# A change to a kernel

A Trainium2 kernel in raw Bass. Each change is traced through the code before it is run; then its result is given, and at the end why.

## The inputs

The reference program's inputs, by name, type and shape:

~~~text
x: float32 [32, 64, 128]
ctx_1024: float32 [32, 64, 128]
g_xattn: float32 [1]
g_ffn: float32 [1]
L0_xattn_Wq: float32 [128, 128]
L0_xattn_bq: float32 [128]
L0_xattn_Wk: float32 [128, 128]
L0_xattn_bk: float32 [128]
L0_xattn_Wv: float32 [128, 128]
L0_xattn_bv: float32 [128]
L0_xattn_Wo: float32 [128, 128]
L0_xattn_bo: float32 [128]
L0_ffn_router_w: float32 [128, 8]
L0_ffn_expert_bias: float32 [8]
L0_ffn_w1: float32 [8, 128, 128]
L0_ffn_w2: float32 [8, 128, 128]
L0_ffn_w3: float32 [8, 128, 128]
L0_ffn_sw1: float32 [128, 128]
L0_ffn_sw2: float32 [128, 128]
L0_ffn_sw3: float32 [128, 128]
~~~

## The kernel

This version passes the check below. Parts that the changes do not touch are left out, as marked.

~~~python
from contextlib import ExitStack
import numpy as np
import concourse.bass as bass
from concourse import mybir
F32 = mybir.dt.float32
F32R = mybir.dt.float32r
I32 = mybir.dt.int32
ALU = mybir.AluOpType
ACT = mybir.ActivationFunctionType
AX_X = mybir.AxisListType.X
D = 128
HEADS, HD = 16, 8
SEQ = 64
CHUNK = 512
PAIRS = CHUNK // D
UNITS = 2 * PAIRS
UH = HEADS // 2
QUAD = 32
COLT = D // QUAD
EXPERTS = 8
ALL_E = EXPERTS + 1
EPS = 1e-5
# ... lines 23 to 30 stand in the diff
    c[:, C_ID:C_ID + D] = np.eye(D)
    c[p, C_EYE + p % QUAD] = 1.0
    for b in range(2):
        c[b * SEQ:b * SEQ + QUAD, C_NEG + b * SEQ:C_NEG + (b + 1) * SEQ] = -1.0
    den = c[:, C_DEN:C_DEN + 64].reshape(D, 2, 2, 2, HD)
    for b in range(2):
# ... lines 37 to 48 stand in the diff
    with ctx:
        def sb(name, shape, dt=F32):
            return ctx.enter_context(nc.sbuf_tensor(name, shape, dt))
        def bank(name):
# ... lines 53 to 72 stand in the diff
        bias_sum = sb("bias_sum", [D, D])
        bias_row = sb("bias_row", [D, D])
        ident = cst[:, C_ID:C_ID + D]
        eye = cst[:, C_EYE:C_EYE + QUAD]
        low = cst[:, C_LOW:C_LOW + 64]
        xc = sb("xc", [D, PAIRS, D])
        ctxT = sb("ctxT", [D, CHUNK])
        xn = sb("xn", [D, PAIRS, D])
        xnT = sb("xnT", [D, CHUNK])
        qT = sb("qT", [D, CHUNK])
        kT = sb("kT", [D, CHUNK])
        q_blk = sb("q_blk", [D, HEADS, CHUNK])
# ... lines 85 to 88 left out
        m_all = sb("m_all", [D, 16])
        m_exp = sb("m_exp", [D, 2, 512], F32R)
        P = sb("P", [D, 2, HEADS, SEQ])
        rden = sb("rden", [D, D])
# ... lines 93 to 99 stand in the diff
        cv = [sb(f"cv{n}", [D, PAIRS]) for n in range(2)]
        mean = [sb(f"mean{n}", [D, PAIRS]) for n in range(2)]
        neg_half = [sb(f"neg_half{n}", [D, PAIRS]) for n in range(2)]
# ... lines 103 to 107 left out
        lg = sb("lg", [D, PAIRS, EXPERTS])
        lmax = sb("lmax", [D, PAIRS])
        lexp = sb("lexp", [D, PAIRS, EXPERTS])
        lsum = sb("lsum", [D, PAIRS])
        score = sb("score", [D, PAIRS, EXPERTS])
        biased = sb("biased", [D, PAIRS, EXPERTS])
        above = sb("above", [D, PAIRS, EXPERTS, EXPERTS])
# ... lines 115 to 121 stand in the diff
        SC = [bank("SC0"), bank("SC1")]
        AV = bank("AV")
# ... lines 124 to 134 stand in the diff
        set_dve = sem("set_dve")
        tg_ready = sem("tg_ready")
        bias_mm = sem("bias_mm")
        bias_ready = sem("bias_ready")
# ... lines 139 to 145 left out
        k_mm = sem("k_mm")
        k_ready = sem("k_ready")
        v_mm = sem("v_mm")
        v_ready = sem("v_ready")
        q_mm = sem("q_mm")
        q_ready = sem("q_ready")
# ... lines 152 to 155 left out
        m_ready = sem("m_ready")
        mexp_ready = sem("mexp_ready")
        shift_mm = sem("shift_mm")
        p_ready = sem("p_ready")
        av_mm = sem("av_mm")
        rden_ready = sem("rden_ready")
        u_ready = sem("u_ready")
        wo_mm = sem("wo_mm")
# ... lines 164 to 170 stand in the diff
        lexp_ready = sem("lexp_ready")
        gate_step = sem("gate_step")
        a1_mm = sem("a1_mm")
        a3_mm = sem("a3_mm")
        th_ready = sem("th_ready")
        sl_ready = sem("sl_ready")
# ... lines 177 to 230 stand in the diff
            store(NCH - 2)
            store(NCH - 1)
            sp.wait_ge(acc_free, 16 * (NCH + 1))
# ... lines 234 to 246 stand in the diff
                at = NEWTON_STEPS * n
                for step in range(NEWTON):
                    wait(pool, s, at)
                    pool.tensor_tensor(t[:], y[:], y[:], ALU.mult).then_inc(s, 1)
                    pool.wait_ge(s, at + 1)
                    pool.tensor_tensor(t[:], t[:], v[:], ALU.mult).then_inc(s, 1)
                    pool.wait_ge(s, at + 2)
                    pool.tensor_tensor(t[:], t[:], three_halves[:], ALU.add).then_inc(s, 1)
                    pool.wait_ge(s, at + 3)
                    pool.tensor_tensor(y[:], y[:], t[:], ALU.mult).then_inc(s, 1)
                    at = at + 4
            def residual(n):
                pool.wait_ge(x_in, 16 * (n + 1))
# ... lines 260 to 296 stand in the diff
                    wait(act, av_mm, PAIRS * n + u // 2 - 1)
# ... lines 298 to 341 stand in the diff
                dve.bn_stats(st[k][:, t, :], src[:, t, :]).then_inc(ln_step[k], 1)
            def norm_seed(n, k):
                s, at = ln_step[k], LN_STEPS * n + PAIRS
                even, odd = st[k][:, :, 0:3], st[k][:, :, 3:6]
                dve.wait_ge(s, at)
                dve.tensor_tensor(dm[k][:], even[:, :, 1], odd[:, :, 1], ALU.subtract).then_inc(s, 1)
                dve.tensor_tensor(sm[k][:], even[:, :, 1], odd[:, :, 1], ALU.add).then_inc(s, 1)
                dve.tensor_tensor(cv[k][:], even[:, :, 2], odd[:, :, 2], ALU.add).then_inc(s, 1)
                dve.wait_ge(s, at + 1)
                dve.scalar_tensor_tensor(out=dm[k][:], in0=dm[k][:], scalar=0.25, in1=dm[k][:],
                                         op0=ALU.mult, op1=ALU.mult).then_inc(s, 1)
                dve.wait_ge(s, at + 2)
                dve.tensor_scalar(mean[k][:], sm[k][:], 0.5, None, ALU.mult).then_inc(s, 1)
                dve.wait_ge(s, at + 3)
                dve.tensor_scalar(cv[k][:], cv[k][:], 1.0 / D, EPS, ALU.mult, ALU.add).then_inc(s, 1)
                dve.wait_ge(s, at + 6)
                wait(dve, newton[k], NEWTON_STEPS * n)
                dve.tensor_tensor(var[k][:], cv[k][:], dm[k][:], ALU.add).then_inc(s, 1)
                dve.wait_ge(s, at + 7)
                dve.tensor_scalar(neg_half[k][:], var[k][:], -0.5, None, ALU.mult).then_inc(s, 1)
# ... lines 362 to 365 left out
                dve.tensor_scalar(rstd[k][:].bitcast(I32), half[k][:].bitcast(I32), -1.0, RSQRT_SEED,
                                  ALU.mult, ALU.add).then_inc(seeded[k], 1)
            def norm_apply(n, k, src, dst, done):
                dve.wait_ge(newton[k], NEWTON_STEPS * (n + 1))
                for t in range(PAIRS):
                    last = dve.tensor_scalar(dst[:, t, :], src[:, t, :], mean[k][:, t:t + 1], rstd[k][:, t:t + 1],
                                             ALU.subtract, ALU.mult)
                last.then_inc(done, 1)
            def x_stats(n):
                dve.wait_ge(x_in, 16 * (n + 1))
                for t in range(PAIRS):
                    norm_stats(n, 0, xc, t)
                norm_seed(n, 0)
# ... lines 379 to 387 stand in the diff
                        at = a * (QUAD + 2 * HD) + b * HD
                        last = dve.tensor_scalar(flat[:, :, at:at + HD], src[:, :, a, :],
                                                 cst[:, C_MASK + b:C_MASK + b + 1], None, ALU.mult)
                last.then_inc(v_ready, 1)
            def unit_max(n, u):
                at = UNITS * n + u
                dve.wait_ge(s_mm, at + 1)
                wait(dve, m_ready, at)
                dve.tensor_reduce(m_part[:], SC[u % 2][:].rearrange("p (k c) -> p k c", c=QUAD), AX_X, ALU.max,
                                  apply_transpose=True).then_inc(part_ready, 1)
                dve.wait_ge(part_ready, at + 1)
                for b in range(2):
                    last = dve.tensor_copy(m_other[b * SEQ:b * SEQ + QUAD, :],
                                           m_part[b * SEQ + QUAD:(b + 1) * SEQ, :])
                last.then_inc(other_ready, 1)
                dve.wait_ge(other_ready, at + 1)
                wait(dve, mexp_ready, at)
                dve.tensor_tensor(m_all[:], m_part[:], m_other[:], ALU.max).then_inc(m_ready, 1)
            def normalise(n, t):
                at = PAIRS * n + t
                dve.wait_ge(av_mm, at + 1)
                wait(dve, u_ready, at)
                dve.reciprocal(rden[:], AV[:, D:2 * D]).then_inc(rden_ready, 1)
                dve.wait_ge(rden_ready, at + 1)
                wait(dve, wo_mm, at)
                dve.tensor_tensor(U[:], AV[:, 0:D], rden[:], ALU.mult).then_inc(u_ready, 1)
            def residual(n, m, t):
                at = PAIRS * n + t
                dve.wait_ge(wo_mm, at + 1)
                if t == 0:
                    dve.wait_ge(xres_ready, n + 1)
                    wait(dve, x2n_ready, n)
                    if m is not None:
                        dve.wait_ge(acc_done, ALL_E * m + 1)
                dve.scalar_tensor_tensor(out=x2[:, t, :], in0=M1[:, t * D:(t + 1) * D], scalar=tg[:, 0:1],
                                         in1=xres[:, t, :], op0=ALU.mult, op1=ALU.add).then_inc(x2_ready, 1)
                dve.wait_ge(x2_ready, at + 1)
                norm_stats(n, 1, x2, t)
            def gates_of(n):
                s, at = gate_step, GATE_STEPS * n
                k = [0]
                def step(ins):
                    k[0] += 1
                    ins.then_inc(s, 1)
                    dve.wait_ge(s, at + k[0])
# ... lines 433 to 435 left out
                dve.tensor_copy(lg[:].rearrange("p t e -> p (t e)"), M1[:, 0:PAIRS * EXPERTS]).then_inc(lg_ready, 1)
                dve.wait_ge(lg_ready, n + 1)
                step(dve.tensor_reduce(lmax[:], lg[:], AX_X, ALU.max))
                dve.tensor_tensor(lg[:], lg[:], over(lmax), ALU.subtract).then_inc(ldiff_ready, 1)
                dve.wait_ge(lexp_ready, n + 1)
# ... lines 441 to 447 stand in the diff
                same = level[:].rearrange("p t e f -> p (t e) f")
                step(dve.tensor_tensor(above[:], other, by_expert(biased), ALU.is_gt))
                step(dve.tensor_tensor(level[:], other, by_expert(biased), ALU.is_ge))
                step(dve.tensor_tensor(level[:].rearrange("p t e f -> p t (e f)"),
                                       level[:].rearrange("p t e f -> p t (e f)"),
                                       low.unsqueeze(1).to_broadcast([D, PAIRS, EXPERTS * EXPERTS]), ALU.mult))
                step(dve.tensor_tensor(pairwise, pairwise, same, ALU.max))
                step(dve.tensor_reduce(rank[:].rearrange("p t e -> p (t e)"), pairwise, AX_X, ALU.add))
                step(dve.scalar_tensor_tensor(out=rank[:], in0=rank[:], scalar=1.5, in1=score[:],
                                              op0=ALU.is_lt, op1=ALU.mult))
                step(dve.tensor_scalar(gate[:], rank[:], tg[:, 1:2], None, ALU.mult))
# ... lines 459 to 480 stand in the diff
                    dve.wait_ge(acc_free, 16 * (n + 1))
                else:
# ... lines 483 to 572 stand in the diff
                    tok = slice(t * D + b * SEQ, t * D + (b + 1) * SEQ)
                    last = pe.matmul(SC[u % 2][b * SEQ:(b + 1) * SEQ, :], kT[:, tok], q_blk[:, hs:hs + UH, tok],
                                     start=True, stop=False, skip_group_check=True)
                last.then_inc(s_mm, 1)
            def shift(n, u):
                pe.wait_ge(mexp_ready, UNITS * n + u + 1)
                pe.matmul(SC[u % 2][:], negr[:], m_exp[:, u % 2, :], start=False, stop=True,
                          skip_group_check=True).then_inc(shift_mm, 1)
            def attention(n, t):
                pe.wait_ge(p_ready, UNITS * n + 2 * t + 2)
                pe.wait_ge(v_ready, n + 1)
                wait(pe, u_ready, PAIRS * n + t)
                for r in range(2):
                    for a in range(2):
                        for j in range(COLT):
                            hd = 4 * j + 2 * r + a
                            pe.matmul(AV[j * QUAD:(j + 1) * QUAD, r * SEQ:(r + 1) * SEQ], v_w[:, t, hd, :],
                                      P[:, t % 2, hd, :], start=(a == 0), stop=(a == 1), skip_group_check=True)
                for a in range(2):
                    for j in range(COLT):
                        den = cst[:, C_DEN + a * QUAD:C_DEN + (a + 1) * QUAD]
                        last = pe.matmul(AV[j * QUAD:(j + 1) * QUAD, D:2 * D], den,
                                         P[:, t % 2, 4 * j + a:4 * j + a + 3:2, :], start=(a == 0), stop=(a == 1),
                                         skip_group_check=True)
                last.then_inc(av_mm, 1)
            def project_out(n, t):
                at = PAIRS * n + t
                pe.wait_ge(u_ready, at + 1)
                if t == 0:
                    wait(pe, lg_ready, n)
                else:
                    pe.wait_ge(x2_ready, at)
                for r in range(2):
                    for b in range(2):
                        last = pe.matmul(M1[b * SEQ:(b + 1) * SEQ, t * D:(t + 1) * D], U[:, r * SEQ:(r + 1) * SEQ],
                                         wob[:, r, b, :], start=(r == 0), stop=(r == 1), skip_group_check=True)
                last.then_inc(wo_mm, 1)
            def turn_x2(n):
                pe.wait_ge(x2n_ready, n + 1)
                for t in range(PAIRS):
# ... lines 613 to 643 stand in the diff
                    if u:
                        shift(n, u - 1)
                    if m is not None:
                        up3(m, u)
                        if u:
                            down(m, u - 1)
                    if u % 2 == 0 and u:
                        attention(n, u // 2 - 1)
# ... lines 652 to 694 stand in the diff
    import concourse.bacc as bacc
    from concourse.bass_utils import run_bass_kernel_spmd
    def arr(a):
        return np.ascontiguousarray(np.asarray(a))
    B, S, _ = x.shape
    woT = arr(L0_xattn_Wo).T
    wo_b = np.zeros((COLT, 2, 2, HD, 2, 2, D), woT.dtype)
# ... lines 702 to 718 stand in the diff
           for n, a in ins.items()}
    out = nc.dram_tensor("out_y", (B * S, D), F32, kind="ExternalOutput").ap()
    block_program(nc, **aps, out=out)
    r = run_bass_kernel_spmd(nc, [{"in_" + n: a for n, a in ins.items()}], core_ids=[0])
    return r.results[0]["out_y"].reshape(B, S, D)
~~~

## The check

Each version is built for the chip and then run in the instruction-level simulator with its race detector on. The run must end, and the outputs must be finite and agree with the reference within bounds. A version can fail by a data race, a semaphore race, a deadlock, NaN or inf, wrong values, a read of memory that it has not written, or a refusal by the build. The simulator fills memory that was never written with NaN and refuses most reads of bytes that still belong to an earlier tile.

## Change 1, to the kernel above

~~~diff
--- before.py
+++ after.py
@@ -23,8 +23,8 @@
 SCALE = float(HD) ** -0.5
 RSQRT_SEED = 1597463007.0
 NEWTON = 3
-C_ID, C_EYE, C_NEG, C_DEN, C_LOW, C_MASK = 0, 128, 160, 288, 352, 416
-C_ALL = 418
+C_ID, C_EYE, C_NEG, C_DEN, C_LOW, C_MASK, C_HEAD = 0, 128, 160, 288, 352, 416, 418
+C_ALL = 434
 def constants():
     c = np.zeros((D, C_ALL), np.float32)
     p = np.arange(D)
@@ -37,12 +37,12 @@
         for hh in range(2):
             den[b * SEQ:(b + 1) * SEQ, hh, hh, b, :] = 1.0
         c[b * SEQ:(b + 1) * SEQ, C_MASK + b] = 1.0
+    c[p, C_HEAD + p // HD] = 1.0
     low = c[:, C_LOW:C_LOW + 64].reshape(D, EXPERTS, EXPERTS)
     for e in range(EXPERTS):
         low[:, e, :e] = 1.0
     return c
-def block_program(nc, x, ctx_t, consts, wq_t, wk_t, wv_t, wo_t, wo_b, cols, bo, gates,
-                  router, ebias, w1, w2, w3, sw1, sw2, sw3, out):
+def block_program(nc, x, ctx_t, proj_w, rest_w, rows, w1, w2, w3, out):
     tokens = x.shape[0]
     NCH = tokens // CHUNK
     ctx = ExitStack()
@@ -53,20 +53,23 @@
             return ctx.enter_context(nc.psum_tensor(name, [D, 512], F32))
         def sem(name):
             return ctx.enter_context(nc.semaphore(name))
-        cst = sb("cst", [D, C_ALL])
-        wq = sb("wq", [D, D])
-        wk = sb("wk", [D, D])
-        wv = sb("wv", [D, D])
-        wo = sb("wo", [D, D])
-        wob = sb("wob", [D, 2, 2, D])
-        col = sb("col", [D, 3])
-        bo_row = sb("bo_row", [D, D])
-        gate_in = sb("gate_in", [D, 2])
-        rw = sb("rw", [D, EXPERTS])
-        eb = sb("eb", [D, EXPERTS])
+        proj_in = sb("proj_in", [D, proj_w.shape[1]])
+        wk, wv, wq = (proj_in[:, k * D:(k + 1) * D] for k in range(3))
+        col = proj_in[:, 3 * D:3 * D + 3]
+        rest_in = sb("rest_in", [D, rest_w.shape[1]])
+        cst = rest_in[:, 0:C_ALL]
+        wo = rest_in[:, C_ALL:C_ALL + D]
+        wob = rest_in[:, C_ALL + D:C_ALL + 5 * D].rearrange("p (a b n) -> p a b n", a=2, b=2)
+        rw = rest_in[:, C_ALL + 5 * D:C_ALL + 5 * D + EXPERTS]
+        rows_in = sb("rows_in", [D, rows.shape[0]])
+        bo_row = rows_in[:, 0:D]
+        eb = rows_in[:, D:D + EXPERTS]
+        gate_in = rows_in[:, D + EXPERTS:D + EXPERTS + 2]
         W1 = sb("W1", [D, ALL_E, D])
         W2 = sb("W2", [D, ALL_E, D])
         W3 = sb("W3", [D, ALL_E, D])
+        W1h, W1l, W3h, W3l = (sb(n, [D, ALL_E, D], F32R) for n in ("W1h", "W1l", "W3h", "W3l"))
+        rwh, rwl = sb("rwh", [D, EXPERTS], F32R), sb("rwl", [D, EXPERTS], F32R)
         negr = sb("negr", [D, D], F32R)
         tg = sb("tg", [D, 2])
         bv_rep = sb("bv_rep", [D, D])
@@ -93,7 +96,7 @@
         U = sb("U", [D, D])
         x2 = sb("x2", [D, PAIRS, D])
         x2n = sb("x2n", [D, PAIRS, D])
-        x2nT = sb("x2nT", [D, CHUNK])
+        x2h, x2l = sb("x2h", [D, CHUNK], F32R), sb("x2l", [D, CHUNK], F32R)
         st = [sb(f"st{n}", [D, PAIRS, 6]) for n in range(2)]
         dm = [sb(f"dm{n}", [D, PAIRS]) for n in range(2)]
         sm = [sb(f"sm{n}", [D, PAIRS]) for n in range(2)]
@@ -115,7 +118,7 @@
         level = sb("level", [D, PAIRS, EXPERTS, EXPERTS])
         rank = sb("rank", [D, PAIRS, EXPERTS])
         gate = sb("gate", [D, PAIRS, EXPERTS])
-        th = sb("th", [D, CHUNK])
+        th = sb("th", [D, 2, CHUNK])
         sl = sb("sl", [D, CHUNK])
         h = sb("h", [D, 2, CHUNK])
         acc = sb("acc", [D, PAIRS, D])
@@ -124,11 +127,16 @@
         M0 = bank("M0")
         M1 = bank("M1")
         A1, A3, Y = bank("A1"), bank("A3"), bank("Y")
-        base_in = sem("base_in")
+        A1s, A3s, Ys = (A1, SC[0]), (A3, SC[1]), (Y, AV)
+        proj_loaded = sem("proj_loaded")
+        rest_loaded = sem("rest_loaded")
         moe_in = sem("moe_in")
+        split_hi = sem("split_hi")
+        split_lo = sem("split_lo")
         x_in = sem("x_in")
         ctx_in = sem("ctx_in")
-        qblk_in = sem("qblk_in")
+        q_low_ready = sem("q_low_ready")
+        q_high_ready = sem("q_high_ready")
         acc_free = sem("acc_free")
         set_pool = sem("set_pool")
         three_ready = sem("three_ready")
@@ -164,7 +172,8 @@
         x2_ready = sem("x2_ready")
         x2n_ready = sem("x2n_ready")
         x2T_mm = sem("x2T_mm")
-        x2T_ready = sem("x2T_ready")
+        x2h_ready = sem("x2h_ready")
+        x2l_ready = sem("x2l_ready")
         rt_mm = sem("rt_mm")
         lg_ready = sem("lg_ready")
         ldiff_ready = sem("ldiff_ready")
@@ -177,54 +186,49 @@
         h_ready = sem("h_ready")
         y_mm = sem("y_mm")
         acc_done = sem("acc_done")
-        BASE = 12 * 16
         LN_STEPS = PAIRS + 8
         NEWTON_STEPS = 4 * NEWTON
         GATE_STEPS = 12
-        QB = 16 * HEADS
         def wait(eng, s, value):
             if not isinstance(value, int) or value > 0:
                 eng.wait_ge(s, value)
+        def spread_on(eng, n, u):
+            eng.wait_ge(m_ready, UNITS * n + u + 1)
+            wait(eng, shift_mm, UNITS * n + u - 1)
+            eng.tensor_tensor(
+                m_exp[:, u % 2, :].rearrange("p (k c) -> p k c", c=QUAD),
+                eye.unsqueeze(1).to_broadcast([D, 16, QUAD]),
+                m_all[:, :].unsqueeze(2).to_broadcast([D, 16, QUAD]), ALU.mult)\
+                .then_inc(mexp_ready, 1)
         block = ctx.enter_context(nc.Block())
         @block.sync
         def _(sp):
-            def load_chunk(n):
+            def load_ctx(n):
                 wait(sp, v_mm, n)
                 sp.dma_start(ctxT[:], ctx_t[:, bass.ts(n, CHUNK)]).then_inc(ctx_in, 16)
+            def load_x(n):
                 wait(sp, xn_ready, n)
                 wait(sp, xres_ready, n)
                 sp.dma_start(xc[:], x[bass.ts(n, CHUNK), :].rearrange("(t p) d -> p t d", p=D))\
                     .then_inc(x_in, 16)
-            def spread_q(n):
-                sp.wait_ge(q_ready, n + 1)
-                for hd in range(HEADS):
-                    rows = slice(hd * HD, (hd + 1) * HD)
-                    sp.dma_start(q_blk[rows, hd, :], qT[rows, :]).then_inc(qblk_in, 16)
             def store(n):
                 sp.wait_ge(acc_done, ALL_E * (n + 1))
                 sp.dma_start(out[bass.ts(n, CHUNK), :].rearrange("(t p) d -> p t d", p=D), acc[:])\
                     .then_inc(acc_free, 16)
             sp.sem_inc(acc_free, 16)
-            load_chunk(0)
-            for dst, src in ((cst, consts), (wk, wk_t), (wv, wv_t), (col, cols), (wq, wq_t),
-                             (wo, wo_t), (rw, router)):
-                sp.dma_start(dst[:], src).then_inc(base_in, 16)
-            sp.dma_start(wob[:], wo_b.rearrange("p (a b n) -> p a b n", a=2, b=2)).then_inc(base_in, 16)
-            sp.dma_start(bo_row[:], bo.rearrange("(a n) -> a n", a=1).to_broadcast([D, D])).then_inc(base_in, 16)
-            sp.dma_start(eb[:], ebias.rearrange("(a n) -> a n", a=1).to_broadcast([D, EXPERTS])).then_inc(base_in, 16)
-            for g in range(2):
-                sp.dma_start(gate_in[:, g:g + 1], gates[g].rearrange("(a n) -> a n", a=1).to_broadcast([D, 1]))\
-                    .then_inc(base_in, 16)
-            sp.wait_ge(set_pool, 1)
-            spread_q(0)
-            load_chunk(1)
-            for dst, many, one in ((W1, w1, sw1), (W3, w3, sw3), (W2, w2, sw2)):
-                sp.dma_start(dst[:, 0:EXPERTS, :], many.rearrange("e p n -> p e n")).then_inc(moe_in, 16)
-                sp.dma_start(dst[:, EXPERTS, :], one).then_inc(moe_in, 16)
-            spread_q(1)
+            load_x(0)
+            sp.dma_start(proj_in[:], proj_w).then_inc(proj_loaded, 16)
+            load_ctx(0)
+            sp.dma_start(rest_in[:], rest_w).then_inc(rest_loaded, 16)
+            sp.dma_start(rows_in[:], rows.rearrange("(a n) -> a n", a=1).to_broadcast([D, rows.shape[0]]))\
+                .then_inc(rest_loaded, 16)
+            for dst, src in ((W1, w1), (W3, w3), (W2, w2)):
+                sp.dma_start(dst[:].rearrange("p e n -> p (e n)"), src).then_inc(moe_in, 16)
+            load_ctx(1)
+            load_x(1)
             def body(n):
-                load_chunk(n + 2)
-                spread_q(n + 2)
+                load_ctx(n + 2)
+                load_x(n + 2)
                 store(n)
             with sp.Fori(0, NCH - 2) as n:
                 body(n)
@@ -234,13 +238,7 @@
         @block.gpsimd
         def _(pool):
             def spread_max(n, u):
-                pool.wait_ge(m_ready, UNITS * n + u + 1)
-                wait(pool, shift_mm, UNITS * n + u - 1)
-                pool.tensor_tensor(
-                    m_exp[:, u % 2, :].rearrange("p (k c) -> p k c", c=QUAD),
-                    eye.unsqueeze(1).to_broadcast([D, 16, QUAD]),
-                    m_all[:, :].unsqueeze(2).to_broadcast([D, 16, QUAD]), ALU.mult)\
-                    .then_inc(mexp_ready, 1)
+                spread_on(pool, n, u)
             def rsqrt_steps(n, k):
                 y, v, t, s = rstd[k], neg_half[k], nwt[k], newton[k]
                 pool.wait_ge(seeded[k], n + 1)
@@ -260,37 +258,45 @@
                 wait(pool, x2_ready, PAIRS * n)
                 pool.tensor_tensor(xres[:], xc[:], bias_row[:, :].unsqueeze(1).to_broadcast([D, PAIRS, D]),
                                    ALU.add).then_inc(xres_ready, 1)
-            def attend(n, project_next):
+            def attend(n, project_next, spread=True):
                 for u in range(UNITS):
-                    spread_max(n, u)
-                    if project_next and u == 5:
+                    if spread:
+                        spread_max(n, u)
+                    if project_next and u == 4:
                         rsqrt_steps(n + 1, 0)
                 if project_next:
                     residual(n + 1)
                 rsqrt_steps(n, 1)
             pool.memset(three_halves[:], 1.5).then_inc(three_ready, 1)
-            pool.memset(q_blk[:], 0.0).then_inc(set_pool, 1)
             pool.memset(v_w[:], 0.0).then_inc(set_pool, 1)
             pool.wait_ge(three_ready, 1)
             rsqrt_steps(0, 0)
             pool.wait_ge(bias_ready, 2)
             residual(0)
-            attend(0, True)
+            attend(0, True, spread=False)
             with pool.Fori(0, NCH - 2) as n:
                 attend(n + 1, True)
             attend(NCH - 1, False)
         @block.scalar
         def _(act):
-            def keys_out(n):
+            def keys_out(n, bank=M0):
                 act.wait_ge(k_mm, n + 1)
-                act.activation(kT[:], M0[:], ACT.Identity, bias=col[:, 1:2]).then_inc(k_ready, 1)
+                act.activation(kT[:], bank[:], ACT.Identity, bias=col[:, 1:2]).then_inc(k_ready, 1)
             def xT_out(n):
                 act.wait_ge(xT_mm, n + 1)
                 act.activation(xnT[:], M0[:], ACT.Copy).then_inc(xT_ready, 1)
             def queries_out(n):
                 act.wait_ge(q_mm, n + 1)
-                wait(act, qblk_in, QB * n)
+                wait(act, q_high_ready, n)
                 act.activation(qT[:], M0[:], ACT.Identity, bias=col[:, 0:1]).then_inc(q_ready, 1)
+            def spread_q(n, first, count):
+                act.wait_ge(q_ready, n + 1)
+                for hd in range(first, first + count):
+                    last = act.activation(q_blk[:, hd, :], qT[:], ACT.Copy, scale=cst[:, C_HEAD + hd:C_HEAD + hd + 1])
+                if first + count == UH:
+                    last.then_inc(q_low_ready, 1)
+                if first + count == HEADS:
+                    last.then_inc(q_high_ready, 1)
             def probs(n, u):
                 act.wait_ge(shift_mm, UNITS * n + u + 1)
                 if u % 2 == 0:
@@ -298,44 +304,56 @@
                 half_heads = P[:, (u // 2) % 2, (u % 2) * UH:(u % 2 + 1) * UH, :]
                 act.activation(half_heads.rearrange("p a b -> p (a b)"), SC[u % 2][:], ACT.Exp, scale=SCALE)\
                     .then_inc(p_ready, 1)
-            def tanh_half(n, e):
+            def tanh_half(n, e, k=0):
                 act.wait_ge(a1_mm, ALL_E * n + e + 1)
-                act.activation(th[:], A1[:], ACT.Tanh, scale=0.5).then_inc(th_ready, 1)
+                act.activation(th[:, k, :], A1s[k][:], ACT.Tanh, scale=0.5).then_inc(th_ready, 1)
             def x2T_out(n):
                 act.wait_ge(x2T_mm, n + 1)
-                act.activation(x2nT[:], M1[:], ACT.Copy).then_inc(x2T_ready, 1)
+                act.activation(x2h[:], M1[:], ACT.Copy).then_inc(x2h_ready, 1)
             def router_exp(n):
                 act.wait_ge(ldiff_ready, n + 1)
                 act.activation(lexp[:], lg[:], ACT.Exp).then_inc(lexp_ready, 1)
-            def project(n):
-                keys_out(n)
-                xT_out(n)
-                queries_out(n)
             def attend(n, m, project_next):
-                for u in range(UNITS):
+                for u in range(UNITS - 1):
                     if m is not None:
                         tanh_half(m, u)
                     if u:
                         probs(n, u - 1)
                 if project_next:
+                    xT_out(n + 1)
+                probs(n, UNITS - 2)
+                if project_next:
+                    queries_out(n + 1)
+                    spread_q(n + 1, 0, 2)
+                probs(n, UNITS - 1)
+                if m is not None:
+                    tanh_half(m, EXPERTS - 1)
+                if project_next:
                     keys_out(n + 1)
-                probs(n, UNITS - 1)
+                    spread_q(n + 1, 2, 4)
                 if m is not None:
                     tanh_half(m, EXPERTS)
                 if project_next:
-                    xT_out(n + 1)
-                    queries_out(n + 1)
+                    spread_q(n + 1, 6, 2)
+                    spread_q(n + 1, UH, UH)
                 x2T_out(n)
                 router_exp(n)
-            act.wait_ge(base_in, BASE)
-            act.activation(tg[:], gate_in[:], ACT.Tanh).then_inc(tg_ready, 1)
-            project(0)
+            act.wait_ge(proj_loaded, 16)
+            keys_out(0, A1)
+            xT_out(0)
+            queries_out(0)
+            act.wait_ge(rest_loaded, 32)
+            spread_q(0, UH, UH)
+            act.activation(tg[:], gate_in, ACT.Tanh).then_inc(tg_ready, 1)
+            act.wait_ge(moe_in, 32)
+            for part, src in ((W1h, W1), (W3h, W3)):
+                act.activation(part[:], src[:], ACT.Copy).then_inc(split_hi, 1)
             attend(0, None, True)
             with act.Fori(0, NCH - 2) as n:
                 attend(n + 1, n, True)
             attend(NCH - 1, NCH - 2, False)
             for e in range(ALL_E):
-                tanh_half(NCH - 1, e)
+                tanh_half(NCH - 1, e, e % 2)
         @block.vector
         def _(dve):
             def norm_stats(n, k, src, t):
@@ -379,9 +397,9 @@
             def x_norm(n):
                 wait(dve, xT_mm, n)
                 norm_apply(n, 0, xc, xn, xn_ready)
-            def values_out(n):
+            def values_out(n, bank=M0):
                 dve.wait_ge(v_mm, n + 1)
-                src = M0[:].rearrange("p (k a d) -> p k a d", a=2, d=HD)
+                src = bank[:].rearrange("p (k a d) -> p k a d", a=2, d=HD)
                 for b in range(2):
                     flat = v_w[:].rearrange("p t (k a) c -> p (t k) (a c)", a=2)
                     for a in range(2):
@@ -441,7 +459,7 @@
                 step(dve.tensor_reduce(lsum[:], lexp[:], AX_X, ALU.add))
                 step(dve.reciprocal(lsum[:], lsum[:]))
                 step(dve.tensor_tensor(score[:], lexp[:], over(lsum), ALU.mult))
-                step(dve.tensor_tensor(biased[:], score[:], eb[:, :].unsqueeze(1).to_broadcast([D, PAIRS, EXPERTS]),
+                step(dve.tensor_tensor(biased[:], score[:], eb.unsqueeze(1).to_broadcast([D, PAIRS, EXPERTS]),
                                        ALU.add))
                 other = biased[:].unsqueeze(2).to_broadcast([D, PAIRS, EXPERTS, EXPERTS])
                 pairwise = above[:].rearrange("p t e f -> p (t e) f")
@@ -459,22 +477,25 @@
                 assert k[0] == GATE_STEPS
             def by_expert(a):
                 return a[:].unsqueeze(3).to_broadcast([D, PAIRS, EXPERTS, EXPERTS])
-            def silu(n, e):
+            def x2_low(n):
+                dve.wait_ge(x2h_ready, n + 1)
+                dve.tensor_tensor(x2l[:], M1[:], x2h[:].bitcast(F32), ALU.subtract).then_inc(x2l_ready, 1)
+            def silu(n, e, k=0):
                 at = ALL_E * n + e
                 dve.wait_ge(th_ready, at + 1)
                 if e:
                     dve.wait_ge(h_ready, at)
-                dve.scalar_tensor_tensor(out=sl[:], in0=th[:], scalar=1.0, in1=A1[:], op0=ALU.add, op1=ALU.mult)\
+                dve.scalar_tensor_tensor(out=sl[:], in0=th[:, k, :], scalar=1.0, in1=A1s[k][:], op0=ALU.add, op1=ALU.mult)\
                     .then_inc(sl_ready, 1)
-            def hidden(n, e):
+            def hidden(n, e, k=0):
                 at = ALL_E * n + e
                 dve.wait_ge(a3_mm, at + 1)
                 dve.wait_ge(sl_ready, at + 1)
                 if e > 1:
                     dve.wait_ge(y_mm, at - 1)
-                dve.scalar_tensor_tensor(out=h[:, e % 2, :], in0=A3[:], scalar=0.5, in1=sl[:],
+                dve.scalar_tensor_tensor(out=h[:, e % 2, :], in0=A3s[k][:], scalar=0.5, in1=sl[:],
                                          op0=ALU.mult, op1=ALU.mult).then_inc(h_ready, 1)
-            def accumulate(n, e):
+            def accumulate(n, e, k=0):
                 at = ALL_E * n + e
                 dve.wait_ge(y_mm, at + 1)
                 if e == 0:
@@ -483,90 +504,117 @@
                     dve.wait_ge(acc_done, at)
                 for t in range(PAIRS):
                     weight = gate[:, t, e:e + 1] if e < EXPERTS else tg[:, 1:2]
-                    last = dve.scalar_tensor_tensor(out=acc[:, t, :], in0=Y[:, t * D:(t + 1) * D], scalar=weight,
+                    last = dve.scalar_tensor_tensor(out=acc[:, t, :], in0=Ys[k][:, t * D:(t + 1) * D], scalar=weight,
                                                     in1=(acc if e else x2)[:, t, :], op0=ALU.mult, op1=ALU.add)
                 last.then_inc(acc_done, 1)
-            def attend(n, m, project_next):
-                for u in range(UNITS):
+            def attend(n, m, project_next, spread=False):
+                for u in range(UNITS - 1):
                     unit_max(n, u)
+                    if spread:
+                        spread_on(dve, n, u)
                     if m is not None:
                         silu(m, u)
                         hidden(m, u)
                         if u:
                             accumulate(m, u - 1)
-                    if project_next and u == 4:
+                    if project_next and u == 3:
                         x_stats(n + 1)
                     if u % 2 == 0 and u:
                         normalise(n, u // 2 - 1)
                     if u % 2 and u > 1:
                         residual(n, m, u // 2 - 1)
-                    if project_next and u == 7:
+                    if project_next and u == 5:
                         x_norm(n + 1)
+                unit_max(n, UNITS - 1)
+                if spread:
+                    spread_on(dve, n, UNITS - 1)
+                if m is not None:
+                    accumulate(m, EXPERTS - 2)
+                    silu(m, EXPERTS - 1)
+                residual(n, m, PAIRS - 2)
+                if m is not None:
+                    hidden(m, EXPERTS - 1)
+                normalise(n, PAIRS - 1)
+                if project_next:
+                    values_out(n + 1)
                 if m is not None:
                     silu(m, EXPERTS)
-                    accumulate(m, EXPERTS - 1)
-                normalise(n, PAIRS - 1)
-                if m is not None:
-                    hidden(m, EXPERTS)
-                if project_next:
-                    values_out(n + 1)
                 residual(n, m, PAIRS - 1)
                 norm_seed(n, 1)
+                if m is not None:
+                    accumulate(m, EXPERTS - 1)
+                    hidden(m, EXPERTS)
                 wait(dve, x2T_mm, n)
+                norm_apply(n, 1, x2, x2n, x2n_ready)
                 if m is not None:
                     accumulate(m, EXPERTS)
-                norm_apply(n, 1, x2, x2n, x2n_ready)
+                x2_low(n)
                 gates_of(n)
             dve.memset(m_other[:], 0.0).then_inc(set_dve, 1)
-            dve.wait_ge(base_in, BASE)
+            dve.memset(bv_rep[:], 0.0).then_inc(set_dve, 1)
+            x_stats(0)
+            dve.wait_ge(proj_loaded, 16)
+            dve.wait_ge(set_dve, 2)
+            dve.tensor_scalar(bv_rep[:], bv_rep[:], col[:, 2:3], None, ALU.add).then_inc(set_dve, 1)
+            dve.wait_ge(rest_loaded, 32)
             dve.tensor_copy(negr[:], cst[:, C_NEG:C_NEG + D]).then_inc(set_dve, 1)
-            dve.memset(bv_rep[:], 0.0).then_inc(set_dve, 1)
-            dve.wait_ge(set_dve, 3)
-            dve.tensor_scalar(bv_rep[:], bv_rep[:], col[:, 2:3], None, ALU.add).then_inc(set_dve, 1)
-            x_stats(0)
+            dve.tensor_copy(rwh[:], rw).then_inc(set_dve, 1)
+            x_norm(0)
+            dve.wait_ge(set_pool, 1)
+            values_out(0, A3)
+            dve.wait_ge(set_dve, 5)
+            dve.tensor_tensor(rwl[:], rw, rwh[:].bitcast(F32), ALU.subtract).then_inc(split_lo, 1)
             dve.wait_ge(bias_mm, 1)
-            dve.tensor_tensor(bias_sum[:], M1[:, 0:D], bo_row[:], ALU.add).then_inc(bias_ready, 1)
+            dve.tensor_tensor(bias_sum[:], M1[:, 0:D], bo_row, ALU.add).then_inc(bias_ready, 1)
+            dve.wait_ge(q_ready, 1)
+            for hd in range(UH):
+                last = dve.tensor_scalar(q_blk[:, hd, :], qT[:], cst[:, C_HEAD + hd:C_HEAD + hd + 1], None, ALU.mult)
+            last.then_inc(q_low_ready, 1)
             dve.wait_ge(bias_ready, 1)
             dve.wait_ge(tg_ready, 1)
             dve.tensor_scalar(bias_row[:], bias_sum[:], tg[:, 0:1], None, ALU.mult).then_inc(bias_ready, 1)
-            x_norm(0)
-            dve.wait_ge(set_pool, 2)
-            values_out(0)
-            attend(0, None, True)
+            attend(0, None, True, spread=True)
+            dve.wait_ge(split_hi, 2)
+            for part, hi, src in ((W1l, W1h, W1), (W3l, W3h, W3)):
+                dve.tensor_tensor(part[:], src[:], hi[:].bitcast(F32), ALU.subtract).then_inc(split_lo, 1)
             with dve.Fori(0, NCH - 2) as n:
                 attend(n + 1, n, True)
             attend(NCH - 1, NCH - 2, False)
             for e in range(ALL_E):
-                silu(NCH - 1, e)
-                hidden(NCH - 1, e)
+                silu(NCH - 1, e, e % 2)
+                hidden(NCH - 1, e, e % 2)
                 if e:
-                    accumulate(NCH - 1, e - 1)
-            accumulate(NCH - 1, EXPERTS)
+                    accumulate(NCH - 1, e - 1, (e - 1) % 2)
+            accumulate(NCH - 1, EXPERTS, EXPERTS % 2)
         @block.tensor
         def _(pe):
-            def keys(n):
+            def keys(n, bank=M0):
                 pe.wait_ge(ctx_in, 16 * (n + 1))
-                wait(pe, q_ready, n)
-                pe.matmul(M0[:], wk[:], ctxT[:], start=True, stop=True).then_inc(k_mm, 1)
-            def values(n):
-                pe.wait_ge(k_ready, n + 1)
+                if bank is M0:
+                    pe.wait_ge(q_ready, n + 1)
+                pe.matmul(bank[:], wk, ctxT[:], start=True, stop=True).then_inc(k_mm, 1)
+            def values(n, bank=M0):
+                if bank is M0:
+                    pe.wait_ge(k_ready, n + 1)
                 for t in range(PAIRS):
-                    last = pe.matmul(M0[:, t * D:(t + 1) * D], ctxT[:, t * D:(t + 1) * D], wv[:],
+                    last = pe.matmul(bank[:, t * D:(t + 1) * D], ctxT[:, t * D:(t + 1) * D], wv,
                                      start=True, stop=True)
                 last.then_inc(v_mm, 1)
             def turn_x(n):
-                pe.wait_ge(v_ready, n + 1)
+                wait(pe, v_ready, n)
                 pe.wait_ge(xn_ready, n + 1)
                 for t in range(PAIRS):
                     last = pe.transpose(M0[:, t * D:(t + 1) * D], xn[:, t, :], ident)
                 last.then_inc(xT_mm, 1)
             def queries(n):
                 pe.wait_ge(xT_ready, n + 1)
-                pe.matmul(M0[:], wq[:], xnT[:], start=True, stop=True).then_inc(q_mm, 1)
+                pe.matmul(M0[:], wq, xnT[:], start=True, stop=True).then_inc(q_mm, 1)
             def scores(n, u):
                 if u == 0:
                     pe.wait_ge(k_ready, n + 1)
-                    pe.wait_ge(qblk_in, QB * (n + 1))
+                    pe.wait_ge(q_low_ready, n + 1)
+                if u == 1:
+                    pe.wait_ge(q_high_ready, n + 1)
                 wait(pe, p_ready, UNITS * n + u - 1)
                 t, hs = u // 2, (u % 2) * UH
                 for b in range(2):
@@ -613,31 +661,38 @@
                     last = pe.transpose(M1[:, t * D:(t + 1) * D], x2n[:, t, :], ident)
                 last.then_inc(x2T_mm, 1)
             def route(n):
-                pe.wait_ge(x2T_ready, n + 1)
+                pe.wait_ge(x2l_ready, n + 1)
                 for t in range(PAIRS):
-                    last = pe.matmul(M1[:, t * EXPERTS:(t + 1) * EXPERTS], x2nT[:, t * D:(t + 1) * D], rw[:],
-                                     start=True, stop=True)
+                    tok = slice(t * D, (t + 1) * D)
+                    dst = M1[:, t * EXPERTS:(t + 1) * EXPERTS]
+                    pe.matmul(dst, x2h[:, tok], rwh[:], start=True, stop=False)
+                    pe.matmul(dst, x2h[:, tok], rwl[:], start=False, stop=False)
+                    last = pe.matmul(dst, x2l[:, tok], rwh[:], start=False, stop=True)
                 last.then_inc(rt_mm, 1)
-            def up1(n, e):
+            def product(dst, hi, lo, xh, xl):
+                pe.matmul(dst, hi, xh, start=True, stop=False)
+                pe.matmul(dst, lo, xh, start=False, stop=False)
+                return pe.matmul(dst, hi, xl, start=False, stop=True)
+            def up1(n, e, k=0, behind=0):
                 if e == 0:
-                    pe.wait_ge(x2T_ready, n + 1)
-                if e:
-                    pe.wait_ge(sl_ready, ALL_E * n + e)
-                pe.matmul(A1[:], W1[:, e, :], x2nT[:], start=True, stop=True).then_inc(a1_mm, 1)
-            def up3(n, e):
-                if e:
-                    pe.wait_ge(h_ready, ALL_E * n + e)
-                pe.matmul(A3[:], W3[:, e, :], x2nT[:], start=True, stop=True).then_inc(a3_mm, 1)
-            def down(n, e):
+                    pe.wait_ge(x2l_ready, n + 1)
+                if e > behind:
+                    pe.wait_ge(sl_ready, ALL_E * n + e - behind)
+                product(A1s[k][:], W1h[:, e, :], W1l[:, e, :], x2h[:], x2l[:]).then_inc(a1_mm, 1)
+            def up3(n, e, k=0, behind=0):
+                if e > behind:
+                    pe.wait_ge(h_ready, ALL_E * n + e - behind)
+                product(A3s[k][:], W3h[:, e, :], W3l[:, e, :], x2h[:], x2l[:]).then_inc(a3_mm, 1)
+            def down(n, e, k=0, behind=0):
                 pe.wait_ge(h_ready, ALL_E * n + e + 1)
-                if e:
-                    pe.wait_ge(acc_done, ALL_E * n + e)
+                if e > behind:
+                    pe.wait_ge(acc_done, ALL_E * n + e - behind)
                 for t in range(PAIRS):
-                    last = pe.matmul(Y[:, t * D:(t + 1) * D], h[:, e % 2, t * D:(t + 1) * D], W2[:, e, :],
+                    last = pe.matmul(Ys[k][:, t * D:(t + 1) * D], h[:, e % 2, t * D:(t + 1) * D], W2[:, e, :],
                                      start=True, stop=True)
                 last.then_inc(y_mm, 1)
             def attend(n, m, project_next):
-                for u in range(UNITS):
+                for u in range(UNITS - 1):
                     scores(n, u)
                     if m is not None:
                         up1(m, u)
@@ -652,43 +707,57 @@
                     if u % 2 and u > 1:
                         project_out(n, u // 2 - 1)
                 if project_next:
+                    turn_x(n + 1)
+                scores(n, UNITS - 1)
+                shift(n, UNITS - 2)
+                if project_next:
+                    queries(n + 1)
+                if m is not None:
+                    down(m, EXPERTS - 2)
+                shift(n, UNITS - 1)
+                if m is not None:
+                    up1(m, EXPERTS - 1)
+                project_out(n, PAIRS - 2)
+                if project_next:
                     keys(n + 1)
-                shift(n, UNITS - 1)
+                if m is not None:
+                    up3(m, EXPERTS - 1)
+                attention(n, PAIRS - 1)
+                if project_next:
+                    values(n + 1)
                 if m is not None:
                     up1(m, EXPERTS)
+                project_out(n, PAIRS - 1)
+                if m is not None:
                     down(m, EXPERTS - 1)
-                attention(n, PAIRS - 1)
-                if m is not None:
                     up3(m, EXPERTS)
-                if project_next:
-                    values(n + 1)
-                    turn_x(n + 1)
-                project_out(n, PAIRS - 1)
-                if project_next:
-                    queries(n + 1)
+                turn_x2(n)
                 if m is not None:
                     down(m, EXPERTS)
-                turn_x2(n)
                 route(n)
-            pe.wait_ge(base_in, BASE)
-            pe.wait_ge(set_dve, 4)
-            pe.matmul(M1[:, 0:D], bv_rep[:], wo[:], start=True, stop=True).then_inc(bias_mm, 1)
-            keys(0)
-            values(0)
+            pe.wait_ge(proj_loaded, 16)
+            keys(0, A1)
+            values(0, A3)
+            pe.wait_ge(rest_loaded, 32)
             turn_x(0)
+            pe.wait_ge(set_dve, 3)
+            pe.matmul(M1[:, 0:D], bv_rep[:], wo, start=True, stop=True).then_inc(bias_mm, 1)
             queries(0)
+            pe.wait_ge(set_dve, 5)
+            pe.wait_ge(split_lo, 1)
             pe.wait_ge(bias_ready, 1)
             attend(0, None, True)
-            pe.wait_ge(moe_in, 6 * 16)
+            pe.wait_ge(moe_in, 48)
+            pe.wait_ge(split_lo, 3)
             with pe.Fori(0, NCH - 2) as n:
                 attend(n + 1, n, True)
             attend(NCH - 1, NCH - 2, False)
             for e in range(ALL_E):
-                up1(NCH - 1, e)
-                up3(NCH - 1, e)
+                up1(NCH - 1, e, e % 2, 1)
+                up3(NCH - 1, e, e % 2, 1)
                 if e:
-                    down(NCH - 1, e - 1)
-            down(NCH - 1, EXPERTS)
+                    down(NCH - 1, e - 1, (e - 1) % 2, 1)
+            down(NCH - 1, EXPERTS, EXPERTS % 2, 1)
 def kernel(x, ctx_1024, g_xattn, g_ffn, L0_xattn_Wq, L0_xattn_bq, L0_xattn_Wk, L0_xattn_bk, L0_xattn_Wv,
            L0_xattn_bv, L0_xattn_Wo, L0_xattn_bo, L0_ffn_router_w, L0_ffn_expert_bias, L0_ffn_w1, L0_ffn_w2,
            L0_ffn_w3, L0_ffn_sw1, L0_ffn_sw2, L0_ffn_sw3):
@@ -702,17 +771,20 @@
     by_head = woT.reshape(COLT, 2, 2, HD, D)
     for b in range(2):
         wo_b[:, :, b, :, :, b, :] = by_head.transpose(0, 2, 3, 1, 4)
+    def side_by_side(routed, shared):
+        both = np.concatenate([arr(routed), arr(shared)[None]], axis=0)
+        return arr(both.transpose(1, 0, 2)).reshape(D, ALL_E * D)
     ins = {
         "x": arr(x).reshape(B * S, D),
         "ctx_t": arr(arr(ctx_1024).reshape(B * S, D).T),
-        "consts": constants(),
-        "wq_t": arr(arr(L0_xattn_Wq).T), "wk_t": arr(arr(L0_xattn_Wk).T), "wv_t": arr(arr(L0_xattn_Wv).T),
-        "wo_t": arr(woT), "wo_b": wo_b.reshape(D, 4 * D),
-        "cols": arr(np.stack([arr(L0_xattn_bq), arr(L0_xattn_bk), arr(L0_xattn_bv)], axis=1)),
-        "bo": arr(L0_xattn_bo), "gates": arr(np.stack([arr(g_xattn), arr(g_ffn)])),
-        "router": arr(L0_ffn_router_w), "ebias": arr(L0_ffn_expert_bias),
-        "w1": arr(L0_ffn_w1), "w2": arr(L0_ffn_w2), "w3": arr(L0_ffn_w3),
-        "sw1": arr(L0_ffn_sw1), "sw2": arr(L0_ffn_sw2), "sw3": arr(L0_ffn_sw3),
+        "proj_w": arr(np.concatenate([arr(L0_xattn_Wk).T, arr(L0_xattn_Wv).T, arr(L0_xattn_Wq).T,
+                                      np.stack([arr(L0_xattn_bq), arr(L0_xattn_bk), arr(L0_xattn_bv)], axis=1)],
+                                     axis=1)),
+        "rest_w": arr(np.concatenate([constants(), woT, wo_b.reshape(D, 4 * D), arr(L0_ffn_router_w)], axis=1)),
+        "rows": arr(np.concatenate([arr(L0_xattn_bo), arr(L0_ffn_expert_bias), arr(g_xattn), arr(g_ffn)])),
+        "w1": side_by_side(L0_ffn_w1, L0_ffn_sw1),
+        "w2": side_by_side(L0_ffn_w2, L0_ffn_sw2),
+        "w3": side_by_side(L0_ffn_w3, L0_ffn_sw3),
     }
     nc = bacc.Bacc("TRN2", target_bir_lowering=False, num_devices=1)
     aps = {n: nc.dram_tensor("in_" + n, a.shape, mybir.dt.from_np(a.dtype), kind="ExternalInput").ap()
~~~

### Trace

1. Hunks in order.
 - Constants: `C_HEAD` at 418, `C_ALL` 434, a one-hot head mask.
 - Inputs packed into `proj_in`, `rest_in`, `rows_in`; new F32R pairs `W1h/W1l/W3h/W3l`, `rwh/rwl`, `x2h/x2l`; `th` has two halves.
 - Bank aliases `A1s, A3s, Ys` over SC[0], SC[1], AV. Semaphores `proj_loaded`, `rest_loaded`, `split_hi`, `split_lo`, `q_low_ready`, `q_high_ready`, `x2h_ready`, `x2l_ready`.
 - SP: separate ctx and x loads, no q_blk DMAs. Pool: no q_blk memset, chunk 0 has no spread. ACT: `spread_q` writes q_blk. DVE: `x2_low`, a reordered attend, a new prologue. PE: three-product matmuls, a reordered attend, a two-bank tail.
 - Host: packed arrays.

2. Space. W1..W3 were 3·9·128·4 = 13824 B; four more F32R copies add 4·4608 = 18432 B. `x2h/x2l` add 2048, `th` 2048. q_blk is 16·512·4 = 32768. Large visible items: q_blk 32 KiB, W 32 KiB, P 2·16·64·4 = 8 KiB, v_w perhaps 16 KiB, and about 15 chunk buffers of 2 KiB. That total lies far below 208 KiB. PSUM still has SC0, SC1, AV, M0, M1, A1, A3, Y, eight banks. This closes.

3. Packing. `proj_w` is [128, 387]: Wk.T, Wv.T, Wq.T, cols; the split is `wk, wv, wq`, in the same order. `rest_w`: 434 + 128 + 512 + 8; `wob` takes C_ALL+D to C_ALL+5D and `rw` follows. `rows`: bo 128, eb 8, then two gates; `gate_in` is two columns. `gates[g]` earlier was broadcast as a one-element vector, so g_xattn is shape (1,) and concatenates. `cst[:, a:b]` slices an AP; `c[p...]` in constants is a numpy array. The w1 pack: both [9,128,128] transposed to [128,9,128], matching `dst[:].rearrange("p e n -> p (e n)")`. `rest_loaded` counts two DMAs and every wait is 32, the full total; `moe_in` has three.

4. `moe_in` at ACT: `act.wait_ge(moe_in, 32)` before reading W1 and W3. Three DMAs share this semaphore: W1, W3, W2, each +16. Can 32 be reached without W1 and W3 both complete? The DMA page of the Trainium skill says the semaphore counts independent engines, and that a later DMA's early completions can fill the count of an earlier one; completion is not FIFO per issuing engine. So with W2 in flight, 32 can be met by W1 (16) + W2 (16), or partial sums, while W3 still lands. SP issues W2 straight after W3, with no wait between them. Nothing else orders W2 after the first 32: the loop on SP runs `for dst, src in ((W1, w1), (W3, w3), (W2, w2))` without any wait. The wait of 32 out of 48 can therefore be met by different increments. This is a fault of the semaphore-race kind, unless the detector treats one queue as ordered.

5. Does another shared count appear in the passing code? `x_in` and `ctx_in`: old `load_chunk(1)` issued x(1) after `xn_ready >= 1`, and xn_ready follows x_in 16, so each increment is ordered. The old `base_in` wait was for the full 12·16, and `moe_in` for 6·16. `qblk_in` was waited at QB·(n+1) with `spread_q(n)` gated on q_ready n+1. q_ready n+1 in turn waited for qblk_in QB·n. So every old wait was for a complete total or a gated one; the partial wait of 32 is new in kind.

6. Could the wait be ordered in another way? Is W2's DMA held until ACT has passed? SP goes from W2 to `load_ctx(1)` which waits v_mm 1, after the issue. So no. For W1 and W3, ACT reads `src[:]` directly after the wait. DVE's reads of W1/W3 come after `split_hi` 2, transitively from ACT, with the same weakness. PE waits `moe_in` 48, complete, before W2.

7. Prologue waits. PE: `proj_loaded` 16, `keys(0, A1)` waits ctx_in 16 and increments k_mm; values writes A3. ACT `keys_out(0, A1)` reads A1. DVE `values_out(0, A3)` waits v_mm 1 and `set_pool` 1 (v_w memset). `xT_out(0)` needs `turn_x(0)`: rest_loaded, xn_ready 1. DVE x_norm(0) needs newton[0] 12 from Pool rsqrt_steps(0,0), which waits seeded, set in x_stats(0); no cycle.
 `set_dve`: memset m_other, memset bv_rep, bv add, negr, rwh: five. DVE waits 2 before the add; only two have been issued. PE waits 3 for bv_rep: third increment in DVE order, since negr and rwh come after; DVE is strict FIFO by the Trainium skill, so counts rise in order on one engine.
 bias: PE bias_mm to M1; DVE bias_sum; q_ready 1 follows queries(0), not blocked by bias_ready. DVE q_blk low half; ACT `spread_q(0, UH, UH)` gives q_high. q_blk is fully written per head over 128 partitions with the mask, so the missing memset is replaced.

8. Chunk 0 attend: DVE `spread_on` waits m_ready at+1 and shift_mm at−1; shift follows mexp from the same DVE at earlier units; fine. `unit_max` waits mexp_ready at. Pool in chunk 0 does only rsqrt_steps and the residual; its chunk-1 spread waits m_ready 9, ordered after DVE's increments through that chain.

9. Steady attend, u = 7. PE order: turn_x(n+1) waits v_ready n+1 and xn_ready n+2; x_norm(n+1) runs on DVE at u=5 after `wait(dve, xT_mm, n+1)`. M0: turn_x overwrites after values_out(n) read; queries waits xT_ready; keys waits q_ready n+2; values waits k_ready. M0 is serial. scores(n,7) waits p_ready 8n+6, ACT probs(n,5), done in the loop at u=6. shift 6, then ACT probs 6 after xT_out. ACT queries_out then waits q_high_ready n+1, its own. spread_q(n+1,0,2) writes q_blk heads 0,1 while scores(n,7) reads heads 8–15; scores(n,6) had read 0–7 before shift 6, which probs(n,6) waited for. High heads are overwritten after probs(n,7), that is after shift 7. Both orders hold. kT is overwritten by keys_out after probs(n,7). Low heads written over three calls: the last with first+count = 8 increments.

10. MoE order: DVE accumulate(m,6), silu(m,7), residual(n,2), hidden(m,7), normalise(3), values_out, silu(8). PE: down(6), up1(7), project_out(2), keys, up3(7), attention(3), values, up1(8) waits sl_ready 9m+8, given by silu 7. project_out(3) waits x2_ready 4n+3 by residual 2. x2_low: DVE reads M1 and x2h, then route waits x2l_ready, so M1 is safe. `x2h` overwritten by ACT after x2T_mm, and PE's down(m,8) and up3(m,8) precede turn_x2 matmuls in PE order except down, which does not read x2h. turn_x2 waits x2n_ready, which DVE issues before accumulate(m,8); PE then does down(8). No cycle.

11. Tail aliases: up1(e=1,k=1) writes SC[0] after probs of the last chunk, since x2l follows; SC[1] and AV likewise. The behind=1 waits lag one, with two banks; each bank is rewritten two experts later, guarded by sl_ready e−1 in up1, h_ready e−1 in up3 and acc_done e−1 in down. Closed.

12. F32R operands have F32R pairs on both sides, `hi[:].bitcast(F32)` for subtraction. `M0` fp32 matmuls use F32 on both sides. Legal on what is printed.

13. Weighing. All other counts close. The one defect is `act.wait_ge(moe_in, 32)` against three unordered +16 DMAs: the count of 32 can include W2's increments while W3 is landing. It arises on every build as an ambiguous wait, whatever the timing, and a race detector is the tool that reports it. The forecast is a semaphore race, with a data race on W3 as the second reading of the same fault.

Verdict before the run: it fails with a semaphore race (chance of passing: 14 in 100).

### Result

The version failed with a semaphore race.

~~~text
SemaphoreRace: Activation (I-421) waits for semaphore $102 moe_in >= 32, which can be met by SP (I-58) (incremented it to 16), SP (I-59) (incremented it to 32) and also by SP (I-59) (incremented it to 32), SP (I-60) (incremented it to 48): on hardware the wait may pass after either.
~~~

## Trying a fix

Step 4 found this. SP I-58, I-59 and I-60 are the W1, W3 and W2 loads; Activation I-421 is `act.wait_ge(moe_in, 32)`. The repair gives W2 its own semaphore, making 32 a full total. Other printed DMA waits need no change.

~~~diff
--- before.py
+++ after.py
@@ -132,4 +132,5 @@
         rest_loaded = sem("rest_loaded")
         moe_in = sem("moe_in")
+        w2_in = sem("w2_in")
         split_hi = sem("split_hi")
         split_lo = sem("split_lo")
@@ -223,6 +224,6 @@
             sp.dma_start(rows_in[:], rows.rearrange("(a n) -> a n", a=1).to_broadcast([D, rows.shape[0]]))\
                 .then_inc(rest_loaded, 16)
-            for dst, src in ((W1, w1), (W3, w3), (W2, w2)):
-                sp.dma_start(dst[:].rearrange("p e n -> p (e n)"), src).then_inc(moe_in, 16)
+            for dst, src, done in ((W1, w1, moe_in), (W3, w3, moe_in), (W2, w2, w2_in)):
+                sp.dma_start(dst[:].rearrange("p e n -> p (e n)"), src).then_inc(done, 16)
             load_ctx(1)
             load_x(1)
@@ -748,5 +749,5 @@
             pe.wait_ge(bias_ready, 1)
             attend(0, None, True)
-            pe.wait_ge(moe_in, 48)
+            pe.wait_ge(w2_in, 16)
             pe.wait_ge(split_lo, 3)
             with pe.Fori(0, NCH - 2) as n:
~~~

With only W1 and W3 on `moe_in`, 32 is its full total, and PE waits for all of W2 through `w2_in`. PE reads W1 and W3 only as split parts, covered by `split_lo` at 3. One semaphore is added and no memory. The remaining risk is a second fault in the reordered attend or the two-bank tail that this race hid; the printed waits there close. Chance of passing: 85 in 100.

The patched version passed the check.

The pass confirms that splitting the shared count was enough: `moe_in` now ends at 32, and `w2_in` at 16 covers the whole of W2. The patch cures the fault; the patched version was not run on a chip. It gives up nothing of the change, since the three loads still go out back to back and ACT still starts its copies without waiting for W2.

## Why change 1 failed

A wait for at least a count of DMA increments is safe against an increment it did not count only if that increment is ordered after the wait, or after the increments that the wait counted. W2's increments were ordered after neither. By the Trainium skill's DMA page, completion is not FIFO per issuing engine, so a later DMA's completions can fill the count meant for an earlier one.

Before the change only PE waited on `moe_in`, for the full `6 * 16`.

On a chip an early pass could copy bytes that have not landed into `W1h` or `W3h`. DVE reads `W1` and `W3` behind `split_hi` alone, so its low parts rest on the same wait and could be wrong too. This harm is inferred from the skill page and was not run on a chip.

The trace in hindsight. The forecast before the run was right. Step 4 decided it, and step 6 confirmed that SP does not hold W2 back; both hold.

Step 4 spells out W1 + W2 with W3 still landing, whereas the message pairs W3 with W2, which leaves W1 open; both mixes follow from one ambiguous count. Step 13's data race on W3 is the same fault, gone once `moe_in` counts W1 and W3 alone.

Step 2's `v_w` "perhaps 16 KiB" is a guess on a declaration left out; the printed uses need 4 pairs of 16 heads of 32 columns, which is 8 KiB, and the fit stands. The pass of the patched version, which keeps the rest of the change, settles the doubts of steps 2 and 7 to 12 for the check only.

To carry over. When several DMAs share a semaphore, check for each wait every increment that it does not count: it must be ordered after the wait, or after the increments that the wait counts. Where it is ordered after neither, give the counted group its own semaphore, wait for the full total, or add the missing order.
